# A change to a kernel

A Trainium2 kernel in raw Bass. Each change is traced through the code before it is run; then its result is given, and at the end why.

## The inputs

The reference program's inputs, by name, type and shape:

~~~text
x: float32 [8, 256, 128]
ctx_1024: float32 [8, 1601, 128]
mask_BxS2_bf0: bool [8, 1601]
g_xattn: float32 [1]
g_ffn: float32 [1]
L0_xattn_Wq: float32 [128, 1024]
L0_xattn_bq: float32 [1024]
L0_xattn_Wk: float32 [128, 1024]
L0_xattn_bk: float32 [1024]
L0_xattn_Wv: float32 [128, 1024]
L0_xattn_bv: float32 [1024]
L0_xattn_Wo: float32 [1024, 128]
L0_xattn_bo: float32 [128]
L0_ffn_W1: float32 [8, 128, 512]
L0_ffn_b1: float32 [8, 512]
L0_ffn_W2: float32 [8, 512, 128]
L0_ffn_b2: float32 [8, 128]
L0_ffn_Wr: float32 [128, 8]
L0_ffn_br: float32 [8]
~~~

## The kernel

This version passes the check below. Parts that the changes do not touch are left out, as marked.

~~~python
import concourse.bass as bass
from concourse import mybir
from contextlib import ExitStack
fp32 = mybir.dt.float32
bf16 = mybir.dt.bfloat16
i32 = mybir.dt.int32
u8 = mybir.dt.uint8
ALU = mybir.AluOpType
ACT = mybir.ActivationFunctionType
AX = mybir.AxisListType
P = 128
B, S, D = 8, 256, 128
SK = 1601
H, DK = 16, 64
E, F = 8, 512
QT = S // P
NT = B * QT
PAIRS = H // 2
FC = F // P
W3 = 3 * P
AHEAD = 3
SUMS = 2
SLOTS = 8
TSLOTS = 4
SCALE = DK ** -0.5
MASKED = -1e30 / SCALE
# ... lines 27 to 30 left out
FULL = SK // P
CAP = B * S + (QT + 1) * P
PADS = QT + 1
PADROW = E * CAP
ROW = 2 * D + 1
MT = (B * S + E * (P - 1)) // P
RING = 8
EARLY = ((B - 1) * S - E * (P - 1) + P - 1) // P
# ... lines 39 to 42 left out
NOBODY = 1 << 20
class Count:
    def __init__(self, engine, sem):
        self.engine, self.sem, self.base, self.n = engine, sem, 0, 0
    def up(self, instruction):
        instruction.then_inc(self.sem, 1)
        self.n += 1
    def wait(self):
        self.engine.wait_ge(self.sem, self.base + self.n)
    def enter(self, turn, each):
        self.fixed, self.base, self.n, self.each = self.base + self.n, self.base + self.n + turn * each, 0, each
    def leave(self, turns):
        assert self.n == self.each, (self.n, self.each)
        self.base, self.n = self.fixed + turns * self.each, 0
def settle(engine):
    engine.nop(nofuse=True)
def wait(engine, sem, value):
    if not isinstance(value, int) or value > 0:
        engine.wait_ge(sem, value)
def flamingo_layer(nc, x, ctx_in, mask, g_attn, g_ffn, wq, bq, wk, bk, wv, bv, wo, bo, w1, b1, w2, b2, wr, br, out):
    ctx = ExitStack()
    with ctx:
# ... lines 65 to 68 left out
        def sem(name):
            return ctx.enter_context(nc.semaphore(name))
        sorted_rows = nc.dram_tensor("sorted_rows", (PADROW + P, ROW), fp32, kind="Internal").ap()
        x_nat = sb("x_nat", [P, NT, D])
        ctx_nat = sb("ctx_nat", [P, NT, D])
        x_norm = sb("x_norm", [P, QT, D])
        ctx_now = sb("ctx_now", [P, QT, D])
        in_T = sb("in_T", [P, 2 * S])
        xT, cT = in_T[:, 0:S], in_T[:, S:2 * S]
        q_T = sb("q_T", [P, PAIRS, S])
        k_T = sb("k_T", [P, PAIRS, S])
        v_nat = sb("v_nat", [P, QT, H * DK])
        o_T = sb("o_T", [P, PAIRS, S])
# ... lines 82 to 90 left out
        mask_all = sb("mask_all", [P, B, S], u8)
        mask_rows = sb("mask_rows", [B, S], u8)
        mask_f = sb("mask_f", [B, S])
        blind = sb("blind", [B, S])
# ... lines 95 to 98 left out
        wq_s = sb("wq_s", [P, H * DK])
        wk_s = sb("wk_s", [P, H * DK])
        wv_s = sb("wv_s", [P, H * DK])
# ... lines 102 to 108 left out
        NB = 3 * PAIRS + E * FC
        bias_rows = sb("bias_rows", [NB, P])
        bias_T = sb("bias_T", [P, NB])
        relu_b1 = sb("relu_b1", [P, E, FC])
        relu_col = sb("relu_col", [P, E, FC, E])
        others_p = sb("others_p", [P, E])
        ones_f = sb("ones_f", [P, E])
# ... lines 116 to 121 left out
        ident = sb("ident", [P, P])
        before = sb("before", [P, P], bf16)
# ... lines 124 to 126 left out
        ctx_buf = sb("ctx_buf", [P, FULL + 1, D])
# ... lines 128 to 142 left out
        rows = sb("rows", [P, QT, ROW])
        token_ids = sb("token_ids", [P, NT], i32)
        x2_T = sb("x2_T", [P, S])
# ... lines 146 to 153 left out
        slot_i = sb("slot_i", [P, QT], i32)
        iota_i = sb("iota_i", [P, 64], i32)
# ... lines 156 to 158 left out
        pad_rows = sb("pad_rows", [P, PADS, ROW])
# ... lines 160 to 173 left out
        tile_expert = sb("tile_expert", [1, NTILES], i32)
        tile_row = sb("tile_row", [1, NTILES], i32)
        pad_at = sb("pad_at", [1, E], i32)
# ... lines 177 to 179 left out
        sel = sb("sel", [E, E, P])
        rest_all = sb("rest_all", [P, E, D])
        tile_in = sb("tile_in", [P, RING, ROW])
# ... lines 183 to 188 left out
        ps_s = [pb("ps_s0"), pb("ps_s1")]
# ... lines 190 to 197 left out
        ps_wvo, ps_blind = ps_w[:, 0:D], ps_w[:, S:S + QT * B]
        ps_mean, ps_y = ps_w[:, 0:P], ps_w[:, P:P + D]
        kv_banks, q_banks = [ps_t[0], ps_t[1], ps_o], [ps_q, ps_kv, ps_w]
        ps_x = ps_s
        ps_h = ps_t
        ps_out = [ps_o, ps_kv]
        ps_c = ps_kv[0:E, 0:D]
        ps_rest = ps_kv[0:E, D:2 * D]
        ps_all = [ps_kv, ps_w]
        ld_x = [sem(f"ld_x{b}") for b in range(2)]
        ld_c = [sem(f"ld_c{b}") for b in range(2)]
        ld_wq, ld_wk, ld_wv, ld_wo = sem("ld_wq"), sem("ld_wk"), sem("ld_wv"), sem("ld_wo")
        ld_bias, ld_small, ld_mask, ld_ffn = sem("ld_bias"), sem("ld_small"), sem("ld_mask"), sem("ld_ffn")
        ld_ctx = sem("ld_ctx")
        ident_ready, const_ready = sem("ident_ready"), sem("const_ready")
        tails_zero = sem("tails_zero")
        pool_chain, dve_chain = sem("pool_chain"), sem("dve_chain")
        biasT_done, biasT_ready = sem("biasT_done"), sem("biasT_ready")
        tg_ready, tgbo_ready = sem("tg_ready"), sem("tgbo_ready")
        xnorm_ready, ctxnow_ready = sem("xnorm_ready"), sem("ctxnow_ready")
        inT_done, inT_ready = sem("inT_done"), sem("inT_ready")
        first_cT_done, first_cT_ready = sem("first_cT_done"), sem("first_cT_ready")
# ... lines 220 to 225 stand in the diff
        pv_done, oT_kept = sem("pv_done"), sem("oT_kept")
        wo_done, x2_ready = sem("wo_done"), sem("x2_ready")
        residual_ready = sem("residual_ready")
        rows_ready, x2T_done, x2T_kept = sem("rows_ready"), sem("x2T_done"), sem("x2T_kept")
        logits_done, choice_ready, rank_done, slots_ready = (sem("logits_done"), sem("choice_ready"),
                                                             sem("rank_done"), sem("slots_ready"))
        scattered = sem("scattered")
# ... lines 233 to 249 left out
        out_stored = [sem(f"out_stored{r}") for r in range(RING)]
        block = ctx.enter_context(nc.Block())
        @block.sync
        def _(sp):
            x_v = x.rearrange("b (t p) d -> p b t d", p=P)
            c_v = ctx_in[:, 0:S, :].rearrange("b (t p) d -> p b t d", p=P)
            x_d = x_nat[:, :, :].rearrange("p (b t) d -> p b t d", t=QT)
# ... lines 257 to 270 stand in the diff
            sp.dma_start(bo_all[:, :], bo.partition_broadcast(P)).then_inc(ld_small, 16)
            sp.dma_start(br_all[:, :], br.partition_broadcast(P)).then_inc(ld_small, 16)
            sp.dma_start(wr_s[:, :], wr).then_inc(ld_small, 16)
            sp.dma_start(x_nat[:, QT:NT, :], x[1:B].rearrange("b (t p) d -> p (b t) d", p=P)).then_inc(ld_x[1], 16)
            for b in range(1, B):
                sp.dma_start(c_d[:, b], c_v[:, b]).then_inc(ld_c[1], 16)
            sp.dma_start(wo_s[:, :, :], wo.rearrange("(c p) d -> p c d", p=P)).then_inc(ld_wo, 16)
            sp.wait_ge(tails_zero, 1)
            sp.dma_start(ctx_buf[:, 0:FULL], ctx_in[0, 0:FULL * P, :].rearrange("(p j) d -> p j d", p=P)
                         ).then_inc(ld_ctx, 16)
            sp.dma_start(ctx_buf[0:TAIL, FULL], ctx_in[0, FULL * P:SK, :]).then_inc(ld_ctx, 16)
# ... lines 282 to 285 left out
            with sp.Fori(1, B) as b:
                sp.wait_ge(ctx_sum_ready, b)
                sp.dma_start(ctx_buf[:, 0:FULL], ctx_in[bass.ds(b, 1), 0:FULL * P, :].rearrange(
                    "o (p j) d -> p (o j) d", p=P)).then_inc(ld_ctx, 16)
                sp.dma_start(ctx_buf[0:TAIL, FULL:FULL + 1], ctx_in[bass.ds(b, 1), FULL * P:SK, :].rearrange(
                    "o p d -> p o d")).then_inc(ld_ctx, 16)
            sp.wait_ge(const_ready, CONSTS)
            sp.dma_start(sorted_rows[PADROW:PADROW + P, :], pad_rows[:, 0, :]).then_inc(padded, 16)
            sp.wait_ge(pad_ready, 1)
            for e in range(SP_PADS):
                at = sp.value_load(pad_at[0:1, e:e + 1], min_val=0, max_val=PADROW - PADS * P)
                sp.dma_start(sorted_rows[bass.ds(at, PADS * P), :].rearrange("(p t) n -> p t n", p=P),
                             pad_rows[:, :, :]).then_inc(padded, 16)
# ... lines 299 to 316 left out
        def _(pool):
            g = nc.gpsimd
            n = Count(pool, pool_chain)
            n.up(g.memset(ident[:, :], 0.0))
            n.wait()
            g.affine_select(out=ident[:, :], in_=ident[:, :], compare_op=ALU.not_equal, fill=1.0, base=0,
                            pattern=[[-1, P]], channel_multiplier=1).then_inc(ident_ready, 1)
            n.up(g.memset(causal[:, :], 0.0))
# ... lines 325 to 331 stand in the diff
                                fill=MASKED, base=0, pattern=[[-1, P]], channel_multiplier=1
                                ).then_inc(const_ready, 1)
            g.affine_select(out=before[:, :], in_=ones_b[:, :], compare_op=ALU.is_gt, fill=0.0, base=0,
                            pattern=[[1, P]], channel_multiplier=-1).then_inc(const_ready, 1)
            g.memset(mean_w[:, :], 1.0 / SK).then_inc(const_ready, 1)
            g.memset(ones_r[:, :], 1.0).then_inc(const_ready, 1)
            g.memset(relu_b1[:, :, :], 0.0).then_inc(const_ready, 1)
# ... lines 339 to 347 stand in the diff
            g.tensor_scalar(tile_f[:, :], iota_i[0:1, 0:NTILES], 1.0, None, ALU.mult).then_inc(const_ready, 1)
            g.tensor_scalar(steps_f[:, :], iota_i[0:1, 0:B * QT], float(P), None, ALU.mult
# ... lines 350 to 361 stand in the diff
                    settle(pool)
                for t, (lo, hi) in enumerate(((0, P), (P, W3))):
                    g.tensor_scalar(prob[:, slot, lo:hi], prob[:, slot, lo:hi], row_inv[:, slot, t:t + 1], 1.0,
                                    ALU.mult, ALU.mult).then_inc(prob_ready, 1)
            def sum_context(b):
                pool.wait_ge(ld_ctx, 32 * b + 32)
                g.tensor_tensor(ctx_buf[:, 0:6, :], ctx_buf[:, 0:6, :], ctx_buf[:, 6:12, :], ALU.add
                                ).then_inc(half_summed, 1)
                pool.wait_ge(half_summed, b + 1)
                g.tensor_tensor(ctx_buf[:, 9:12, :], ctx_buf[:, 0:3, :], ctx_buf[:, 3:6, :], ALU.add
                                ).then_inc(csum_ready, 1)
            def residual_of(b):
                wait(pool, x2_ready, 2 * b)
                pool.wait_ge(ld_x[1], 16)
                pool.wait_ge(y_kept, b + 1)
                g.tensor_tensor(residual[:, :, :], x_nat[:, bass.ds(b * QT, QT), :],
                                tg_bo[:, None, :].to_broadcast([P, QT, D]), ALU.add).then_inc(base_ready, 1)
# ... lines 379 to 383 left out
                g.tensor_tensor(residual[:, :, :], residual[:, :, :], blind_y[:, :, :], ALU.add
# ... lines 385 to 392 left out
            def batch(b, first=False, last=False):
                for j in range(PAIRS):
                    if not (last and j >= PAIRS - SUMS):
                        for h in range(2):
                            normalise(8 * b + j + SUMS, h, (2 * (j + SUMS) + h) % SLOTS)
# ... lines 398 to 408 left out
            for j in range(SUMS):
# ... lines 410 to 419 left out
            for e in range(SP_PADS, E):
                at = pool.value_load(pad_at[0:1, e:e + 1], min_val=0, max_val=PADROW - PADS * P)
                pool.dma_start(sorted_rows[bass.ds(at, PADS * P), :].rearrange("(p t) n -> p t n", p=P),
                               pad_rows[:, :, :]).then_inc(pool_padded, 16)
            out_rows = out.rearrange("b s d -> (b s) d")
            def store(tile, r):
                pool.wait_ge(out_ready, tile + 1)
                settle(pool)
                g.indirect_dma_start(
                    out=out_rows, out_offset=bass.IndirectOffsetOnAxis(
                        ap=tile_in[:, r, 2 * D:ROW].bitcast(i32), axis=0),
                    in_=tile_out[:, r, :], in_offset=None, bounds_check=B * S - 1, oob_is_err=False
# ... lines 432 to 443 left out
        def _(act):
            s = nc.scalar
            def context_now(b):
                act.wait_ge(ld_c[1], 16 * (B - 1))
                wait(act, inT_done, b)
                s.activation(ctx_now[:, :, :], ctx_nat[:, bass.ds(b * QT, QT), :], ACT.Copy
                             ).then_inc(ctxnow_ready, 1)
            def keep_inT(b):
                act.wait_ge(inT_done, b + 1)
                s.activation(in_T[:, :], ps_q[:, :], ACT.Copy).then_inc(inT_ready, 1)
            def keep_q(p, j, bank=ps_q):
                act.wait_ge(q_done, p + 1)
                s.activation(q_T[:, j, :], bank[:, 0:S], ACT.Identity,
                             bias=bias_T[:, j:j + 1]).then_inc(q_act, 1)
            def keep_kv(p, j, bank=ps_kv):
                act.wait_ge(kv_done, p + 1)
                s.activation(k_T[:, j, :], bank[:, 0:S], ACT.Identity,
                             bias=bias_T[:, PAIRS + j:PAIRS + j + 1]).then_inc(k_kept, 1)
                s.activation(v_nat[:, :, j * P:(j + 1) * P],
                             bank[:, S:2 * S].rearrange("p (t n) -> p t n", t=QT), ACT.Copy).then_inc(v_kept, 1)
            def keep_oT(b, p, j):
                act.wait_ge(pv_done, p + 1)
                wait(act, wo_done, b)
                s.activation(o_T[:, j, :], ps_o[:, 0:S], ACT.Identity,
                             bias=bias_T[:, 2 * PAIRS + j:2 * PAIRS + j + 1]).then_inc(oT_kept, 1)
            def exponential(p, h, slot):
                head = 2 * p + h
                act.wait_ge(max_ready, 2 * head + 2)
                wait(act, probT_done, head + 1 - SLOTS)
                for t, (lo, hi) in enumerate(((0, P), (P, W3))):
                    s.activation(prob[:, slot, lo:hi], masked[:, slot % 2, lo:hi], ACT.Exp,
                                 bias=neg_max[:, slot, t:t + 1], scale=-1.0,
                                 accum_out=row_sum[:, slot, t:t + 1]).then_inc(exp_done, 1)
            def keep_wvT(half):
                act.wait_ge(wvT_done, half + 1)
                s.activation(wv_T[:, half * (PAIRS // 2):(half + 1) * (PAIRS // 2), :],
# ... lines 480 to 492 left out
            def keep_x2T(b):
                act.wait_ge(x2T_done, b + 1)
                s.activation(x2_T[:, :], ps_w[:, S:2 * S], ACT.Copy).then_inc(x2T_kept, 1)
            def batch(b, first=False, last=False):
                for j in range(PAIRS):
# ... lines 498 to 501 left out
                    if not (last and j >= PAIRS - AHEAD):
                        for h in range(2):
                            exponential(8 * b + j + AHEAD, h, (2 * (j + AHEAD) + h) % SLOTS)
                    if not last:
                        if j > 0:
                            if Q_ON_ACT(j - 1):
                                keep_q(8 * (b + 1) + j - 1, j - 1)
# ... lines 509 to 518 left out
                    if last and j == REST_AT + 1:
                        keep_rest(0)
                        keep_rest(1)
                    if j == 0 and not last:
                        keep_inT(b + 1)
                if not last:
                    keep_kv(8 * (b + 1) + 7, 7)
            def keep_rest(half):
# ... lines 527 to 532 stand in the diff
            s.activation(bias_T[:, :], ps_w[:, 0:NB], ACT.Copy).then_inc(biasT_ready, 1)
            act.wait_ge(biasT_ready, 1)
            for j in range(PAIRS):
                if j == X_AT:
# ... lines 537 to 550 stand in the diff
            batch(B - 1, last=True)
            def keep_tileT(tile, r):
                act.wait_ge(tileT_done, tile + 1)
                s.activation(tile_T[:, r % 2, :], ps_x[r % 2][:, 0:P], ACT.Copy).then_inc(tileT_kept, 1)
            def keep_hidden(tile, r):
                act.wait_ge(h_done, tile + 1)
                for c in range(FC):
                    s.activation(hidden[:, r % 2, c * P:(c + 1) * P], ps_h[r % 2][:, c * P:(c + 1) * P], ACT.Relu,
# ... lines 559 to 588 left out
        def _(dve):
            v = nc.vector
            n = Count(dve, dve_chain)
            def inverse_root_step(step, a, y, t, final):
                n.wait()
                if step == 0:
                    n.up(v.tensor_scalar(y.bitcast(i32), a.bitcast(i32), -0.5, RS_MAGIC, ALU.mult, ALU.add))
# ... lines 596 to 599 left out
                else:
                    n.up(v.scalar_tensor_tensor(out=final if step == 9 else y, in0=t, scalar=1.5, in1=y,
                                                op0=ALU.add, op1=ALU.mult))
            def norm_stats(b):
                for t in range(b * QT, (b + 1) * QT):
                    n.up(v.bn_stats(stats[:, t, :], x_nat[:, t, :]))
            def norm_sums(b):
                n.wait()
                for t in range(b * QT, (b + 1) * QT):
                    n.up(v.bn_aggr(mv[:, t, :], stats[:, t, :]))
            def norm_scales(lo, hi, step):
                if step == 0:
                    n.wait()
                    n.up(v.tensor_scalar(rs_a[:, lo:hi], mv[:, lo:hi, 1], EPS, None, ALU.add))
                elif step < 11:
                    inverse_root_step(step - 1, rs_a[:, lo:hi], rs_y[:, lo:hi], rs_t[:, lo:hi], rstd[:, lo:hi])
                else:
                    n.wait()
                    n.up(v.scalar_tensor_tensor(out=nmr[:, lo:hi], in0=mv[:, lo:hi, 0], scalar=-1.0,
                                                in1=rstd[:, lo:hi], op0=ALU.mult, op1=ALU.mult))
            def normalise_x(b):
                wait(dve, inT_done, b)
                for t in range(QT):
                    i = b * QT + t
                    v.tensor_scalar(x_norm[:, t, :], x_nat[:, bass.ds(i, 1), :], rstd[:, bass.ds(i, 1)],
                                    nmr[:, bass.ds(i, 1)], ALU.mult, ALU.add).then_inc(xnorm_ready, 1)
            def mask_of(b):
                for lo, hi, keys in ((0, P, P), (P, W3, S)):
                    n.up(v.scalar_tensor_tensor(out=mask_now[:, lo:hi], in0=mask_all[:, bass.ds(b, 1), 0:keys],
                                                scalar=MASKED, in1=causal[:, lo:hi], op0=ALU.mult, op1=ALU.add))
                n.wait()
            def maximum(p, h, slot):
                head = 2 * p + h
                dve.wait_ge(scores_done, p + 1)
                wait(dve, exp_done, 2 * (head - 1))
                settle(dve)
                for t, (lo, hi) in enumerate(((0, P), (P, W3))):
                    v.tensor_tensor_reduce(out=masked[:, slot % 2, lo:hi], in0=ps_s[slot % 2][:, lo:hi],
                                           in1=mask_now[:, lo:hi], scale=-SCALE, scalar=FLOOR, op0=ALU.add,
                                           op1=ALU.min, accum_out=neg_max[:, slot, t:t + 1]).then_inc(max_ready, 1)
            def fix_sums(p, slot):
                dve.wait_ge(exp_done, 4 * p + 4)
                n.up(v.tensor_scalar(row_fix[:, slot:slot + 2, :], row_sum[:, slot:slot + 2, :], 1e-30, None,
                                     ALU.max))
            def invert_sums(p, slot):
                wait(dve, prob_ready, 4 * (p + 1) - 2 * SLOTS)
                n.wait()
                v.reciprocal(row_inv[:, slot:slot + 2, :], row_fix[:, slot:slot + 2, :]).then_inc(inv_ready, 1)
# ... lines 648 to 652 left out
            def keep_q(p, j, bank=ps_q):
                dve.wait_ge(q_done, p + 1)
                v.tensor_scalar(q_T[:, j, :], bank[:, 0:S], bias_T[:, j:j + 1], None, ALU.add).then_inc(q_dve, 1)
            def second_norm(b, step, bank=ps_w):
                a, y, t_ = rs_a[:, 0:QT], rs_y[:, 0:QT], rs_t[:, 0:QT]
                if step == 0:
# ... lines 659 to 661 left out
                    for t in range(QT):
                        v.scalar_tensor_tensor(out=rows[:, t, 0:D], in0=bank[:, t * D:(t + 1) * D],
                                               scalar=tg[:, 0:1], in1=residual[:, t, :], op0=ALU.mult, op1=ALU.add
                                               ).then_inc(x2_ready, 1)
                    n.up(v.tensor_copy(rows[:, :, 2 * D].bitcast(i32), token_ids[:, bass.ds(b * QT, QT)]))
# ... lines 667 to 675 left out
                elif step == 3:
                    n.wait()
                    n.up(v.tensor_scalar(a, mv2[:, :, 1], EPS, None, ALU.add))
                elif step < 14:
                    inverse_root_step(step - 4, a, y, t_, rstd2[:, :])
# ... lines 681 to 684 left out
                elif step == 15:
                    n.wait()
                    for t in range(QT):
                        v.tensor_scalar(rows[:, t, D:2 * D], rows[:, t, 0:D], rstd2[:, t:t + 1], nmr2[:, t:t + 1],
                                        ALU.mult, ALU.add).then_inc(rows_ready, 1)
            def choose(b, step):
                number = e_less[:, None, :].to_broadcast([P, QT, E])
                if step == 0:
                    dve.wait_ge(logits_done, b + 1)
                    n.up(v.tensor_tensor(logits[:, :, :], ps_lg, br_all[:, None, :].to_broadcast([P, QT, E]), ALU.add))
# ... lines 695 to 712 left out
            def place(b, step):
                if step == 0:
                    dve.wait_ge(rank_done, b + 1)
                    n.wait()
                    n.up(v.tensor_tensor(rank[:, :, :], ps_rk, next_row[:, None, :].to_broadcast([P, QT, E]), ALU.add))
                elif step == 1:
                    n.wait()
                    n.up(v.tensor_tensor(rank[:, :, :], rank[:, :, :], choice[:, :, :], ALU.mult))
                    n.up(v.tensor_tensor(next_row[:, :], next_row[:, :], ps_ct, ALU.add))
# ... lines 722 to 727 left out
            def sum_context(b):
                dve.wait_ge(csum_ready, b + 1)
                wait(dve, mean_done, b)
                v.reduce_sum(ctx_sum[:, :], ctx_buf[:, 9:13, :].rearrange("p j d -> p d j"), AX.X
                             ).then_inc(ctx_sum_ready, 1)
            def bias_columns(step):
                b1_T = bias_T[:, 3 * PAIRS:NB].rearrange("p (e c) -> p e c", e=E)
# ... lines 735 to 741 left out
            def tiles_so_far(extra):
                n.up(v.scalar_tensor_tensor(out=count_1[:, :], in0=next_row[0:1, :], scalar=float(extra),
                                            in1=region[0:1, :], op0=ALU.add, op1=ALU.subtract))
# ... lines 745 to 761 left out
            def first_rows(k0, k1):
                n.up(v.scalar_tensor_tensor(out=tab_f[:, 1, k0:k1], in0=tile_f[:, 0:k1 - k0], scalar=float(P),
                                            in1=tab_f[:, 1, k0:k1], op0=ALU.mult, op1=ALU.add))
            def early_table(step):
# ... lines 766 to 769 left out
                elif step == 1:
                    n.up(v.tensor_tensor_scan(tiles_to[:, :], ones_r[0:1, 0:E], tiles_e[:, :], 0.0, ALU.mult, ALU.add))
                    n.up(v.tensor_scalar(jump[:, :], tiles_e[:, :], -float(P), float(CAP), ALU.mult, ALU.add))
# ... lines 773 to 775 left out
                elif step == 3:
                    jumps_of(0, EARLY)
                    n.up(v.tensor_scalar(before_e[:, :], before_e[:, :], float(EARLY), None, ALU.add))
# ... lines 779 to 786 left out
                elif step == 6:
                    n.up(v.tensor_scalar(tile_row[:, 0:EARLY], tab_f[:, 1, 0:EARLY], float(PADROW), None, ALU.min))
                    n.up(v.tensor_scalar(jump_late[:, :], jump_late[:, :], float(P), float(CAP), ALU.mult, ALU.add))
                elif step == 7:
                    v.engine_nop().then_inc(early_table_ready, 1)
            def late_table(step):
# ... lines 793 to 797 left out
                elif step == 2:
                    n.up(v.tensor_tensor_scan(tiles_to[:, :], ones_r[0:1, 0:E], tiles_e[:, :], 0.0, ALU.mult, ALU.add))
                    n.up(v.scalar_tensor_tensor(out=jump[:, :], in0=tiles_e[:, :], scalar=-float(P),
                                                in1=jump_late[:, :], op0=ALU.mult, op1=ALU.add))
# ... lines 802 to 809 left out
                elif step == 7:
                    n.up(v.tensor_scalar(tile_row[:, EARLY:NTILES], tab_f[:, 1, EARLY:NTILES], start_late[0:1, 0:1],
                                         float(PADROW), ALU.add, ALU.min))
                elif step == 8:
                    v.engine_nop().then_inc(table_ready, 1)
            def between(b, j, at, first, last):
                here = 6 * j + at
                if first:
                    if here < 3 * (B - 2):
                        if here % 3 == 1:
                            norm_stats(2 + here // 3)
                        if here % 3 == 2:
                            norm_sums(2 + here // 3)
                    if 20 <= here < 32:
                        norm_scales(2 * QT, NT, here - 20)
# ... lines 825 to 839 left out
                if last and here == 36:
                    dve.wait_ge(empty_done, 1)
                    v.tensor_tensor(empty[:, :], ps_c, b2_s[:, :], ALU.add).then_inc(empty_kept, 1)
                if last and here == 41:
                    dve.wait_ge(rest_done, 1)
                    v.tensor_tensor(rest[:, :], ps_rest, b2_s[:, :], ALU.add).then_inc(rest_ready, 1)
# ... lines 846 to 848 left out
            def batch(b, first=False, last=False):
                for j in range(PAIRS):
                    p = 8 * b + j
                    ahead = not (last and j >= PAIRS - AHEAD)
                    if j == 0 and not last:
                        normalise_x(b + 1)
                    if not (last and j >= PAIRS - SUMS):
                        fix_sums(p + SUMS, 2 * (j + SUMS) % SLOTS)
                        invert_sums(p + SUMS, 2 * (j + SUMS) % SLOTS)
                    for h in range(2):
                        if ahead:
                            maximum(p + AHEAD, h, (2 * (j + AHEAD) + h) % SLOTS)
# ... lines 861 to 865 left out
                    if not last and j > 0 and not Q_ON_ACT(j - 1):
                        keep_q(8 * (b + 1) + j - 1, j - 1)
                    between(b, j, 4, first, last)
                    between(b, j, 5, first, last)
                    if j == PAIRS - AHEAD - 1 and not last:
                        dve.wait_ge(max_ready, 4 * 8 * (b + 1))
# ... lines 872 to 877 left out
                                                 ).then_inc(blind_ready, 1)
                if not last:
                    keep_q(8 * (b + 1) + 7, 7)
            dve.wait_ge(ld_x[0], 16)
            norm_stats(0)
            norm_sums(0)
            for step in range(12):
# ... lines 885 to 915 stand in the diff
            dve.wait_ge(const_ready, CONSTS)
            with dve.Fori(1, B - 1) as b:
                n.enter(b - 1, PER_BATCH)
                batch(b)
                n.leave(B - 2)
            batch(B - 1, last=True)
            def weights_of(tile, r, part):
# ... lines 923 to 929 left out
            def rest_to(tile, r, turn):
                dve.wait_ge(tile_loaded[r], 16 * turn + 16)
                v.scalar_tensor_tensor(out=tile_in[:, r, 0:D], in0=rest_all[:, bass.ds(expert, 1), :],
                                       scalar=tg[:, 1:2], in1=tile_in[:, r, 0:D], op0=ALU.mult, op1=ALU.add
                                       ).then_inc(based, 1)
            def finish(tile, r):
                dve.wait_ge(y2_done, tile + 1)
                dve.wait_ge(based, tile + 1)
                v.scalar_tensor_tensor(out=tile_out[:, r, :], in0=ps_out[r % 2][:, 0:D], scalar=tg[:, 1:2],
                                       in1=tile_in[:, r, 0:D], op0=ALU.mult, op1=ALU.add).then_inc(out_ready, 1)
# ... lines 940 to 989 left out
            for tile in range(MT - 2, MT):
                finish(tile, tile % RING)
        @block.tensor
        def _(pe):
            t_ = nc.tensor
            def mm(out_, lhsT, rhs, start=True, stop=True, loose=False):
                return t_.matmul(out_, lhsT, rhs, start=start, stop=stop, skip_group_check=loose)
# ... lines 997 to 1026 stand in the diff
                last.then_inc(kv_done, 1)
            def project_kv(b, j):
                p = 8 * b + j
                pe.wait_ge(k_kept, p)
                pe.wait_ge(v_kept, p)
                keys_and_values(j, ps_kv)
# ... lines 1033 to 1046 stand in the diff
                        mine = slice(h * DK, (h + 1) * DK)
                        last = mm(ps_s[h][:, t * P:t * S + (t + 1) * P - t * P], q_T[mine, j, t * P:(t + 1) * P],
                                  k_T[mine, j, 0:(t + 1) * P])
                last.then_inc(scores_done, 1)
            def transpose_probs(p, h, slot):
                head = 2 * p + h
                pe.wait_ge(prob_ready, 2 * head + 2)
                wait(pe, probT_kept, head - 1)
                for i in range(3):
                    last = t_.transpose(ps_t[slot % 2][:, i * P:(i + 1) * P], prob[:, slot, i * P:(i + 1) * P],
                                        ident[:, :])
                last.then_inc(probT_done, 1)
            def values(p, j):
# ... lines 1060 to 1062 left out
                for t in range(QT):
                    for h in range(2):
                        slot = (2 * j + h) % TSLOTS
                        last = mm(ps_o[h * DK:(h + 1) * DK, t * P:S],
                                  v_nat[:, t, (2 * j + h) * DK:(2 * j + h + 1) * DK],
                                  prob_T[:, slot, t * S:t * S + S - t * P], start=t == 0, stop=t == QT - 1)
# ... lines 1069 to 1079 left out
            def norm_transposes(b, upto):
                pe.wait_ge(rows_ready, 2 * b + 2)
                wait(pe, y_kept, upto)
                for t in range(QT):
                    last = t_.transpose(ps_w[:, S + t * P:S + (t + 1) * P], rows[:, t, D:2 * D], ident[:, :])
# ... lines 1085 to 1097 left out
            def wv_transposes(half):
                wait(pe, wvT_kept, half)
                for i in range(PAIRS // 2):
                    c = half * (PAIRS // 2) + i
                    last = t_.transpose(ps_w[:, i * P:(i + 1) * P], wv_s[:, c * P:(c + 1) * P], ident[:, :])
                last.then_inc(wvT_done, 1)
            def wv_through_wo():
                pe.wait_ge(wvT_kept, 2)
                pe.wait_ge(ld_wo, 16)
# ... lines 1107 to 1109 left out
                for t in range(QT):
                    last = t_.transpose(ps_blind[:, t * B:(t + 1) * B], blind[:, t * P:(t + 1) * P], ident[0:B, 0:B])
                last.then_inc(wvo_done, 1)
            def mean_of(b):
                pe.wait_ge(ctx_sum_ready, b + 1)
                wait(pe, x2_ready, 2 * b)
                mm(ps_mean, ctx_sum[:, :], mean_w[:, :]).then_inc(mean_done, 1)
            def mean_through_wvo(b):
                pe.wait_ge(mean_kept, b + 1)
                mm(ps_y, ctx_mean[:, :], wvo[:, :]).then_inc(y_done, 1)
# ... lines 1120 to 1127 stand in the diff
                              start=c + t == 0, stop=c == PAIRS - 1, loose=True)
                if c == PAIRS - 1:
                    last.then_inc(wo_done, 1)
            def rest_product():
                pe.wait_ge(empty_kept, 1)
                mm(ps_rest, others_p[0:E, :], empty[:, :]).then_inc(rest_done, 1)
            def rest_everywhere():
                pe.wait_ge(rest_ready, 1)
                pe.wait_ge(slots_ready, B - 1)
                for half in range(2):
                    for i in range(E // 2):
                        last = mm(ps_all[half][:, i * D:(i + 1) * D], sel[:, half * (E // 2) + i, :], rest[:, :])
# ... lines 1140 to 1151 left out
            def batch(b, first=False, last=False):
                for j in range(PAIRS):
                    p = 8 * b + j
                    if not (last and j >= PAIRS - AHEAD):
                        scores(p + AHEAD, (j + AHEAD) % PAIRS, b + (j + AHEAD) // PAIRS)
# ... lines 1157 to 1175 left out
                    if last:
                        for e in EMPTY_AT.get(j, ()):
# ... lines 1178 to 1199 left out
                    project_q(b + 1, 7)
                    project_kv(b + 1, 7)
            pe.wait_ge(ident_ready, 1)
            pe.wait_ge(ld_c[0], 16)
            for t in range(QT):
                last = t_.transpose(ps_s[0][:, t * P:(t + 1) * P], ctx_nat[:, t, :], ident[:, :])
            last.then_inc(first_cT_done, 1)
# ... lines 1207 to 1226 stand in the diff
                transpose_probs(0, h, h)
            batch(0, first=True)
            pe.wait_ge(ld_small, 16 * 5)
            with pe.Fori(1, B - 1) as b:
                batch(b)
            batch(B - 1, last=True)
            def tile_transpose(tile, r, turn):
                pe.wait_ge(tile_loaded[r], 16 * turn + 16)
                wait(pe, tileT_kept, tile - 1)
                t_.transpose(ps_x[r % 2][:, 0:P], tile_in[:, r, D:2 * D], ident[:, :]).then_inc(tileT_done, 1)
# ... lines 1237 to 1274 left out
                    first_product(tile, (EARLY + r) % RING)
                    tile_transpose(tile + 1, (EARLY + r + 1) % RING, i + (EARLY + r + 1) // RING)
                    pe.wait_ge(w2_ready, tile)
                    second_product(tile - 1, (EARLY + r - 1) % RING)
            pe.wait_ge(w2_ready, MT)
            second_product(MT - 1, (MT - 1) % RING)
def Q_ON_ACT(j):
# ... lines 1282 to 1288 stand in the diff
_INS = ['x', 'ctx_1024', 'mask_BxS2_bf0', 'g_xattn', 'g_ffn', 'L0_xattn_Wq', 'L0_xattn_bq', 'L0_xattn_Wk', 'L0_xattn_bk',
        'L0_xattn_Wv', 'L0_xattn_bv', 'L0_xattn_Wo', 'L0_xattn_bo', 'L0_ffn_W1', 'L0_ffn_b1', 'L0_ffn_W2', 'L0_ffn_b2',
        'L0_ffn_Wr', 'L0_ffn_br']
def kernel(**inputs):
    import numpy as np
    import concourse.bacc as bacc
    from concourse.bass_utils import run_bass_kernel_spmd
# ... lines 1296 to 1301 left out
    result = nc.dram_tensor("out_0", (B, S, D), fp32, kind="ExternalOutput").ap()
# ... lines 1303 to 1305 left out
~~~

## The check

Each version is built for the chip and then run in the instruction-level simulator with its race detector on. The run must end, and the outputs must be finite and agree with the reference within bounds. A version can fail by a data race, a semaphore race, a deadlock, NaN or inf, wrong values, a read of memory that it has not written, or a refusal by the build. The simulator fills memory that was never written with NaN and refuses most reads of bytes that still belong to an earlier tile.

## Change 1, to the kernel above

~~~diff
--- before.py
+++ after.py
@@ -220,6 +220,7 @@
         q_done, kv_done = sem("q_done"), sem("kv_done")
         k_kept, v_kept = sem("k_kept"), sem("v_kept")
         q_act, q_dve = sem("q_act"), sem("q_dve")
+        q_first = sem("q_first")
         scores_done, max_ready, exp_done = sem("scores_done"), sem("max_ready"), sem("exp_done")
         inv_ready, prob_ready = sem("inv_ready"), sem("prob_ready")
         probT_done, probT_kept = sem("probT_done"), sem("probT_kept")
@@ -257,14 +258,14 @@
             c_d = ctx_nat[:, :, :].rearrange("p (b t) d -> p b t d", t=QT)
             sp.dma_start(x_d[:, 0], x_v[:, 0]).then_inc(ld_x[0], 16)
             sp.dma_start(c_d[:, 0], c_v[:, 0]).then_inc(ld_c[0], 16)
-            sp.dma_start(wk_s[:, :], wk).then_inc(ld_wk, 16)
-            for i, (b_, n) in enumerate(((bq, PAIRS), (bk, PAIRS), (bv, PAIRS))):
-                sp.dma_start(bias_rows[i * PAIRS:i * PAIRS + n, :],
-                             b_.rearrange("(n p) -> n p", p=P)).then_inc(ld_bias, 16)
-            sp.dma_start(bias_rows[3 * PAIRS:NB, :], b1.rearrange("e (c p) -> (e c) p", p=P)).then_inc(ld_bias, 16)
-            sp.dma_start(wv_s[:, :], wv).then_inc(ld_wv, 16)
-            sp.dma_start(wq_s[:, :], wq).then_inc(ld_wq, 16)
-            sp.dma_start(mask_all[:, :, :], mask[:, 0:S].partition_broadcast(P)).then_inc(ld_mask, 16)
+            for half in range(2):
+                cols = slice(half * H * DK // 2, (half + 1) * H * DK // 2)
+                sp.dma_start(wk_s[:, cols], wk[:, cols]).then_inc(ld_wk, 16)
+                sp.dma_start(wv_s[:, cols], wv[:, cols]).then_inc(ld_wv, 16)
+                sp.dma_start(wq_s[:, cols], wq[:, cols]).then_inc(ld_wq, 16)
+                if half == 0:
+                    sp.dma_start(mask_all[:, 0, :], mask[0:1, 0:S].partition_broadcast(P)).then_inc(ld_mask, 16)
+            sp.dma_start(mask_all[:, 1:B, :], mask[1:B, 0:S].partition_broadcast(P)).then_inc(ld_mask, 16)
             sp.dma_start(mask_rows[:, :], mask[:, 0:S]).then_inc(ld_mask, 16)
             sp.dma_start(gates[:, 0:1], g_attn.partition_broadcast(P)).then_inc(ld_small, 16)
             sp.dma_start(gates[:, 1:2], g_ffn.partition_broadcast(P)).then_inc(ld_small, 16)
@@ -325,7 +326,6 @@
             n.up(g.memset(ones_b[:, :], 1.0))
             n.up(g.memset(ones_f[:, :], 1.0))
             n.up(g.memset(eye[:, :, :], 0.0))
-            n.up(g.memset(sel[:, :, :], 0.0))
             n.wait()
             for c0 in (0, 2 * P):
                 g.affine_select(out=causal[:, c0:c0 + P], in_=causal[:, c0:c0 + P], compare_op=ALU.is_ge,
@@ -339,9 +339,7 @@
             n.up(g.iota(iota_i[:, :], pattern=[[1, 64]], base=0, channel_multiplier=0))
             g.iota(token_ids[:, :], pattern=[[P, NT]], base=0, channel_multiplier=1).then_inc(const_ready, 1)
             g.memset(early_e[:, :], 0.0).then_inc(const_ready, 1)
-            n.up(g.memset(pad_rows[:, :, :], 0.0))
             n.wait()
-            g.memset(pad_rows[:, :, 2 * D:ROW].bitcast(i32), NOBODY).then_inc(const_ready, 1)
             g.tensor_scalar(e_less[:, :], iota_i[:, 0:E], -1000.0, None, ALU.add).then_inc(const_ready, 1)
             g.tensor_scalar(region[:, :], iota_i[:, 0:E], float(CAP), None, ALU.mult).then_inc(const_ready, 1)
             g.tensor_scalar(next_row[:, :], iota_i[:, 0:E], float(CAP), None, ALU.mult).then_inc(const_ready, 1)
@@ -350,12 +348,17 @@
                             ).then_inc(const_ready, 1)
             g.affine_select(out=eye[:, :, :], in_=eye[:, :, :], compare_op=ALU.not_equal, fill=1.0, base=0,
                             pattern=[[1, E], [-1, E]], channel_multiplier=0).then_inc(const_ready, 1)
+            g.affine_select(out=others_p[:, :], in_=ones_f[:, 0:E], compare_op=ALU.not_equal, fill=0.0, base=0,
+                            pattern=[[-1, E]], channel_multiplier=1).then_inc(const_ready, 1)
+            g.memset(ctx_buf[:, FULL, :], 0.0).then_inc(tails_zero, 1)
+            pool.wait_ge(max_ready, 1)
+            n.up(g.memset(sel[:, :, :], 0.0))
+            n.up(g.memset(pad_rows[:, :, :], 0.0))
+            n.wait()
             g.affine_select(out=sel[:, :, :], in_=sel[:, :, :], compare_op=ALU.not_equal,
                             fill=1.0, base=0, pattern=[[-1, E], [0, P]], channel_multiplier=1
                             ).then_inc(const_ready, 1)
-            g.affine_select(out=others_p[:, :], in_=ones_f[:, 0:E], compare_op=ALU.not_equal, fill=0.0, base=0,
-                            pattern=[[-1, E]], channel_multiplier=1).then_inc(const_ready, 1)
-            g.memset(ctx_buf[:, FULL, :], 0.0).then_inc(tails_zero, 1)
+            g.memset(pad_rows[:, :, 2 * D:ROW].bitcast(i32), NOBODY).then_inc(const_ready, 1)
             def normalise(p, h, slot):
                 if h == 0:
                     pool.wait_ge(inv_ready, p + 1)
@@ -527,6 +530,10 @@
                 act.wait_ge(rest_spread, half + 1)
                 s.activation(rest_all[:, half * (E // 2):(half + 1) * (E // 2), :],
                              ps_all[half][:, :].rearrange("p (e d) -> p e d", d=D), ACT.Copy).then_inc(rest_kept, 1)
+            for i, b_ in enumerate((bq, bk, bv)):
+                act.dma_start(bias_rows[i * PAIRS:(i + 1) * PAIRS, :],
+                              b_.rearrange("(n p) -> n p", p=P)).then_inc(ld_bias, 16)
+            act.dma_start(bias_rows[3 * PAIRS:NB, :], b1.rearrange("e (c p) -> (e c) p", p=P)).then_inc(ld_bias, 16)
             act.wait_ge(first_cT_done, 1)
             s.activation(cT, ps_s[0][:, 0:S], ACT.Copy).then_inc(first_cT_ready, 1)
             act.wait_ge(biasT_done, 1)
@@ -537,14 +544,11 @@
                     act.wait_ge(inT_done, 1)
                     s.activation(xT, ps_s[1][:, 0:S], ACT.Copy).then_inc(inT_ready, 1)
                 keep_kv(j, j, kv_banks[j % 3])
+                for ahead in EXP_AT.get(j, ()):
+                    for h in range(2):
+                        exponential(ahead, h, 2 * ahead + h)
             act.wait_ge(ld_small, 16 * 5)
             s.activation(tg[:, :], gates[:, :], ACT.Tanh).then_inc(tg_ready, 1)
-            for j in range(PAIRS):
-                if 3 <= j < 3 + AHEAD:
-                    for h in range(2):
-                        exponential(j - 3, h, 2 * (j - 3) + h)
-                if Q_ON_ACT(j):
-                    keep_q(j, j, q_banks[j % 3])
             batch(0, first=True)
             with act.Fori(1, B - 1) as b:
                 batch(b)
@@ -885,31 +889,43 @@
                 norm_scales(0, QT, step)
             n.wait()
             normalise_x(0)
-            dve.wait_ge(ld_mask, 16 * 2)
-            dve.wait_ge(const_ready, CONSTS)
+            dve.wait_ge(ld_mask, 16)
+            dve.wait_ge(const_ready, 2)
             mask_of(0)
             dve.wait_ge(biasT_ready, 1)
-            for j in range(PAIRS):
-                if j > 2:
-                    norm_scales(QT, 2 * QT, 2 * j - 6)
-                if 3 <= j < 3 + AHEAD:
-                    for h in range(2):
-                        maximum(j - 3, h, 2 * (j - 3) + h)
-                if not Q_ON_ACT(j):
-                    keep_q(j, j, q_banks[j % 3])
-                if j > 2:
-                    norm_scales(QT, 2 * QT, 2 * j - 5)
-                if 4 <= j < 4 + SUMS:
-                    fix_sums(j - 4, 2 * (j - 4))
-                    invert_sums(j - 4, 2 * (j - 4))
-                if j == 1:
-                    dve.wait_ge(ld_x[1], 16)
-                    norm_stats(1)
-                if j == 2:
-                    norm_sums(1)
+            def first_q(j):
+                dve.wait_ge(q_done, j + 1)
+                v.tensor_scalar(q_T[:, j, :], q_banks[j % 3][:, 0:S], bias_T[:, j:j + 1], None, ALU.add
+                                ).then_inc(q_first, 1)
+            def first_maximum(p):
+                for h in range(2):
+                    maximum(p, h, 2 * p + h)
+            def first_sums(p):
+                fix_sums(p, 2 * p)
+                invert_sums(p, 2 * p)
+            first_q(0)
+            first_maximum(0)
+            first_q(1)
+            dve.wait_ge(ld_x[1], 16)
+            norm_stats(1)
+            first_q(2)
+            first_maximum(1)
+            first_sums(0)
+            first_q(3)
+            norm_sums(1)
+            norm_scales(QT, 2 * QT, 0)
+            norm_scales(QT, 2 * QT, 1)
+            first_maximum(2)
+            first_sums(1)
+            for j in range(4, PAIRS):
+                first_q(j)
+                norm_scales(QT, 2 * QT, 2 * j - 6)
+                norm_scales(QT, 2 * QT, 2 * j - 5)
             for h in range(2):
                 norm_scales(QT, 2 * QT, 10 + h)
                 keep_probT(0, h, h)
+            dve.wait_ge(ld_mask, 16 * 3)
+            dve.wait_ge(const_ready, CONSTS)
             n.wait()
             batch(0, first=True)
             dve.wait_ge(ld_small, 16 * 5)
@@ -997,30 +1013,34 @@
             def input_transposes(b):
                 pe.wait_ge(xnorm_ready, 2 * b + 2)
                 pe.wait_ge(ctxnow_ready, b)
-                pe.wait_ge(q_act, 4 * b)
-                pe.wait_ge(q_dve, 4 * b)
+                all_q_kept(b - 1)
                 for t in range(QT):
                     t_.transpose(ps_q[:, t * P:(t + 1) * P], x_norm[:, t, :], ident[:, :])
                 for t in range(QT):
                     last = t_.transpose(ps_q[:, S + t * P:S + (t + 1) * P], ctx_now[:, t, :], ident[:, :])
                 last.then_inc(inT_done, 1)
+            def all_q_kept(b):
+                if isinstance(b, int) and b == 0:
+                    pe.wait_ge(q_first, PAIRS)
+                else:
+                    pe.wait_ge(q_act, 4 * b)
+                    pe.wait_ge(q_dve, 4 * b)
             def q_kept(b, j):
                 if Q_ON_ACT(j):
-                    pe.wait_ge(q_act, 4 * b + j // 2 + 1)
+                    pe.wait_ge(q_act, 4 * (b - 1) + j // 2 + 1)
                 else:
-                    pe.wait_ge(q_dve, 4 * b + j // 2 + 1)
+                    pe.wait_ge(q_dve, 4 * (b - 1) + j // 2 + 1)
             def project_q(b, j):
                 if j == 0:
                     pe.wait_ge(inT_ready, b + 1)
-                    pe.wait_ge(q_act, 4 * b)
-                    pe.wait_ge(q_dve, 4 * b)
+                    all_q_kept(b - 1)
                 else:
                     q_kept(b, j - 1)
                 mm(ps_q[:, 0:S], wq_s[:, j * P:(j + 1) * P], xT).then_inc(q_done, 1)
             def keys_and_values(j, bank, first=False):
                 mm(bank[:, 0:S], wk_s[:, j * P:(j + 1) * P], cT)
                 if first:
-                    pe.wait_ge(ld_wv, 16)
+                    pe.wait_ge(ld_wv, 16 + 16 * (j // (PAIRS // 2)))
                 for t in range(QT):
                     last = mm(bank[:, S + t * P:S + (t + 1) * P], cT[:, t * P:(t + 1) * P],
                               wv_s[:, j * P:(j + 1) * P])
@@ -1033,14 +1053,20 @@
             def first_kv(j):
                 wait(pe, k_kept, j - 2)
                 wait(pe, v_kept, j - 2)
-                keys_and_values(j, kv_banks[j % 3], j == 0)
+                if j % (PAIRS // 2) == 0:
+                    pe.wait_ge(ld_wk, 16 + 16 * (j // (PAIRS // 2)))
+                keys_and_values(j, kv_banks[j % 3], j % (PAIRS // 2) == 0)
             def first_q(j):
-                if j > 2:
-                    q_kept(0, j - 3)
+                if j % (PAIRS // 2) == 0:
+                    pe.wait_ge(ld_wq, 16 + 16 * (j // (PAIRS // 2)))
+                wait(pe, q_first, j - 2)
                 mm(q_banks[j % 3][:, 0:S], wq_s[:, j * P:(j + 1) * P], xT).then_inc(q_done, 1)
             def scores(p, j, b):
                 pe.wait_ge(k_kept, p + 1)
-                q_kept(b, j)
+                if isinstance(b, int) and b == 0:
+                    pe.wait_ge(q_first, j + 1)
+                else:
+                    q_kept(b, j)
                 wait(pe, max_ready, 4 * p)
                 for t in range(QT):
                     for h in range(2):
@@ -1120,8 +1146,7 @@
             def last_projection(c):
                 b = B - 1
                 if c == 0:
-                    pe.wait_ge(q_act, 4 * B)
-                    pe.wait_ge(q_dve, 4 * B)
+                    all_q_kept(b)
                 pe.wait_ge(oT_kept, 8 * b + c + 1)
                 for t in range(QT):
                     last = mm(ps_q[:, t * P:(t + 1) * P], o_T[:, c, t * P:(t + 1) * P], wo_s[:, c, :],
@@ -1207,20 +1232,31 @@
             pe.wait_ge(ld_bias, 16 * 4)
             t_.transpose(ps_w[:, 0:NB], bias_rows[:, :], ident[0:NB, 0:NB]).then_inc(biasT_done, 1)
             pe.wait_ge(first_cT_ready, 1)
-            pe.wait_ge(ld_wk, 16)
-            for j in range(PAIRS):
-                if j == X_AT:
-                    pe.wait_ge(xnorm_ready, QT)
-                    for t in range(QT):
-                        last = t_.transpose(ps_s[1][:, t * P:(t + 1) * P], x_norm[:, t, :], ident[:, :])
-                    last.then_inc(inT_done, 1)
+            def first_inputs():
+                pe.wait_ge(xnorm_ready, QT)
+                for t in range(QT):
+                    last = t_.transpose(ps_s[1][:, t * P:(t + 1) * P], x_norm[:, t, :], ident[:, :])
+                last.then_inc(inT_done, 1)
+            for j in range(X_AT):
                 first_kv(j)
-            pe.wait_ge(ld_wq, 16)
+            first_inputs()
+            first_kv(X_AT)
             pe.wait_ge(inT_ready, 1)
-            for j in range(PAIRS):
+            first_q(0)
+            scores(0, 0, 0)
+            first_kv(3)
+            first_q(1)
+            first_kv(4)
+            first_q(2)
+            scores(1, 1, 0)
+            first_kv(5)
+            first_q(3)
+            first_kv(6)
+            first_q(4)
+            scores(2, 2, 0)
+            first_kv(7)
+            for j in range(5, PAIRS):
                 first_q(j)
-                if 2 <= j < 2 + AHEAD:
-                    scores(j - 2, j - 2, 0)
             pe.wait_ge(const_ready, CONSTS)
             pe.wait_ge(v_kept, PAIRS)
             for h in range(2):
@@ -1282,7 +1318,8 @@
     return j % 2 == 0
 EMPTY_AT = {0: (0, 1), 1: (2, 3), 2: (4,), 3: (5,), 4: (6,), 5: (7,)}
 REST_AT = 6
-X_AT = 3
+X_AT = 2
+EXP_AT = {3: (0,), 6: (1,), 7: (2,)}
 LN_AT = 1
 CONSTS = 17
 PER_BATCH = 37
~~~

### Trace

1. The hunks, in order.
 - Semaphores: `q_first` is new.
 - SP: `wk_s`, `wv_s` and `wq_s` load in two column halves of 512, each half adding 16 to `ld_wk`, `ld_wv` or `ld_wq`. The mask loads as batch 0, then batches 1 to 7, then `mask_rows`, all on `ld_mask`. The bias loads leave SP.
 - Pool: `sel`, `pad_rows` and their `const_ready` increments move behind `pool.wait_ge(max_ready, 1)`. `others_p` and the `ctx_buf` tail come before it.
 - ACT: takes the bias DMAs. The first exponentials move into the `keep_kv` loop by `EXP_AT`. The first `keep_q` calls go.
 - DVE: waits `ld_mask` 16 and `const_ready` 2, keeps all eight first q tiles on `q_first`, and waits the full counts later.
 - PE: `q_act`/`q_dve` counts shift by one batch. Weight waits are split 16 and 32. Keys/values, q and scores are interleaved.
 - Constants: `X_AT` is 2, `EXP_AT` is new.

2. PE and DVE order at the start: does it deadlock? PE runs kv0, kv1, `first_inputs`, kv2, q0, scores 0, kv3, q1, kv4, q2, scores 1, kv5, q3, kv6, q4, scores 2, kv7, q5 to q7. ACT runs kv0, kv1, xT, kv2, kv3, exp 0, kv4, kv5, kv6, exp 1, kv7, exp 2.
 - kv3 needs `k_kept` 1. kv6 needs 4, which ACT reaches before exp 0. kv7 needs 5, which follows exp 0. Exp 0 needs `max_ready` 2 and 4, from scores 0 and `first_q(0)`, both earlier.
 - DVE's maximum for pair 1, head 2, waits `exp_done` 2 and head 3 waits 4; exp 0 gives 4.
 - Scores 2 waits `max_ready` 8, which pair 1 supplies.
 - Maximum 2 (heads 4 and 5) waits `exp_done` 6 and 8, from exp 1 after kv6, and kv6 is issued before scores 2.
 - `first_sums(1)` waits `exp_done` 8, given by exp 1.
 - DVE's `first_q(4)` follows maximum 2, and PE issued q4 before scores 2. q7 waits `q_first` 5. No cycle appears.

3. Are PSUM banks reused too early? kv bank j % 3 is refilled after `k_kept` and `v_kept` j-2, so kv3 waits for kv0's copy. q3 in `ps_q` waits `q_first` 1. q2 writes `ps_w`, which held the bias transpose, and its own wait is for 0, so none is issued. But scores 0 comes earlier in PE's order and waits `q_first` 1, and DVE passes `dve.wait_ge(biasT_ready, 1)` before that increment. `ps_s[1]` held xT until `inT_ready` 1, which PE waits for before scores 0. `ps_s[0]` is covered by `first_cT_ready`.

4. Do the shifted q counts agree? ACT and DVE now make no `q_act`/`q_dve` increments for batch 0, and four each per later batch. For b = 1, j = 0, the wait is `q_act` 4·0 + 0 + 1 = 1, the first later increment. In a middle turn, `input_transposes(b + 1)` calls `all_q_kept(b)`, 4b: for b = 3, 12, made by batches 1 to 3. The last projection calls `all_q_kept(7)`, 28 = 4·7. Batch 0 to 1 takes the integer branch, `q_first` 8. The counts meet.

5. Pool and DVE constants. Is `const_ready` 2 enough for `mask_of(0)`? Its first two increments are the two causal selects at c0 = 0 and 256, issued after `n.wait()` on the memset. All the increments come from Pool, whose queue the Trainium skill calls strict FIFO. `pool.wait_ge(max_ready, 1)` depends on DVE's maximum 0, which needs only count 2, not 17, so there is no circle. The moved `sel` and `pad_rows` memsets get their own `n.wait()`. Readers of the rest wait for `CONSTS`: PE before `transpose_probs`, SP before storing pad rows, DVE before `batch(0)`. The moves conserve 17: `sel` and `pad_rows` give their increments later and `others_p` stays.

6. DVE norms: scales steps run 0, 1, then 2j-6 and 2j-5 for j = 4 to 7, that is 2 to 9, then 10 and 11. `norm_stats(1)` follows `ld_x[1]`, and `norm_sums` opens with `n.wait()`. The order is complete. The bias loads on ACT are four DMAs, and PE waits for all of them with `pe.wait_ge(ld_bias, 16 * 4)`, a full total.

7. Split weight loads: which increments meet `ld_wk` 16? SP issues `wk` half 0 and, after `wv`, `wq` and the first mask row, `wk` half 1, with no wait between. Both add 16 to `ld_wk`. PE's `first_kv(0)` waits 16 + 16·(0 // 4) = 16, and the total reaches 32. The Trainium skill on DMA says that a DMA's 16 is made of separate +1 writes by engines finishing independently, and that when two DMAs in flight share one semaphore, a wait for the first 16 can be met partly by the second's early completions. So 15 engines of half 0 plus one of half 1 satisfy the wait, while one engine's eight partitions of `wk_s[:, 0:512]` are not landed.

8. Could something order the halves? One queue is no order: the same skill states that completion is not FIFO per issuing engine, and nothing orders DMAs across the 16 engines. SP issues everything in the loop back to back. The first SP wait printed, `sp.wait_ge(tails_zero, 1)`, comes long after both halves. Nothing between the two `wk` halves waits on `ld_wk`. Before the change, `ld_wk`, `ld_wv` and `ld_wq` had one DMA each, and `ld_bias`, `ld_small` and `ld_mask` were waited at their totals. `ld_x` and `ld_c` have separate semaphores for batch 0 and for the rest.

9. The same pattern recurs. `pe.wait_ge(ld_wv, 16 + ...)` at j = 0 and `pe.wait_ge(ld_wq, 16 + ...)` at j = 0 each wait for half of 32. `dve.wait_ge(ld_mask, 16)` waits for one of three DMAs, total 48, all issued without a wait between, before `mask_of(0)` reads `mask_all[:, 0]`. The waits for 32 and 48 are totals and close.

10. Operand shapes: `mask_all[:, 0, :]` is [128, 256], while the broadcast of `mask[0:1, 0:S]` may keep a unit dimension, [128, 1, 256]. The element counts agree at 256 per partition. The Trainium skill does not say whether the builder minds; this remains a small doubt. The half-column slices are 2 KiB runs per row, 128 partitions, legal for SP.

11. Weighing: the reordered start has no cycle found, and the banks and q counts close. The one open fault is partial waits on semaphores shared by DMAs in flight: `ld_mask`, `ld_wk`, `ld_wv` and `ld_wq`, of which DVE or PE meets one early. Each such wait can be met by different increments, whatever the timing of this run turns out to be; reading unlanded weights would be the consequence. The forecast is a semaphore race. The main way it is wrong is a checker that takes DMAs of one queue to complete in order.

Verdict before the run: it fails with a semaphore race (chance of passing: 23 in 100).

### Result

The version failed with a semaphore race.

~~~text
SemaphoreRace: PE (I-3645) waits for semaphore $105 ld_wk >= 16, which can be met by SP (I-54) (incremented it to 16) and also by SP (I-58) (incremented it to 32): on hardware the wait may pass after either.
~~~

## Trying a fix

Step 7 found this: the message's `ld_wk >= 16` is `first_kv(0)`'s wait, and I-54 and I-58 are SP's two halves. Step 9 adds `ld_wv`, `ld_wq` and `ld_mask`. Each half, and batch 0's mask, needs its own semaphore.

~~~diff
--- before.py
+++ after.py
@@ -222,4 +222,8 @@
         q_act, q_dve = sem("q_act"), sem("q_dve")
         q_first = sem("q_first")
+        wk_in = [ld_wk, sem("ld_wk_late")]
+        wv_in = [ld_wv, sem("ld_wv_late")]
+        wq_in = [ld_wq, sem("ld_wq_late")]
+        ld_mask_first = sem("ld_mask_first")
         scores_done, max_ready, exp_done = sem("scores_done"), sem("max_ready"), sem("exp_done")
         inv_ready, prob_ready = sem("inv_ready"), sem("prob_ready")
@@ -261,9 +265,9 @@
             for half in range(2):
                 cols = slice(half * H * DK // 2, (half + 1) * H * DK // 2)
-                sp.dma_start(wk_s[:, cols], wk[:, cols]).then_inc(ld_wk, 16)
-                sp.dma_start(wv_s[:, cols], wv[:, cols]).then_inc(ld_wv, 16)
-                sp.dma_start(wq_s[:, cols], wq[:, cols]).then_inc(ld_wq, 16)
+                sp.dma_start(wk_s[:, cols], wk[:, cols]).then_inc(wk_in[half], 16)
+                sp.dma_start(wv_s[:, cols], wv[:, cols]).then_inc(wv_in[half], 16)
+                sp.dma_start(wq_s[:, cols], wq[:, cols]).then_inc(wq_in[half], 16)
                 if half == 0:
-                    sp.dma_start(mask_all[:, 0, :], mask[0:1, 0:S].partition_broadcast(P)).then_inc(ld_mask, 16)
+                    sp.dma_start(mask_all[:, 0, :], mask[0:1, 0:S].partition_broadcast(P)).then_inc(ld_mask_first, 16)
             sp.dma_start(mask_all[:, 1:B, :], mask[1:B, 0:S].partition_broadcast(P)).then_inc(ld_mask, 16)
             sp.dma_start(mask_rows[:, :], mask[:, 0:S]).then_inc(ld_mask, 16)
@@ -890,5 +894,5 @@
             n.wait()
             normalise_x(0)
-            dve.wait_ge(ld_mask, 16)
+            dve.wait_ge(ld_mask_first, 16)
             dve.wait_ge(const_ready, 2)
             mask_of(0)
@@ -925,5 +929,5 @@
                 norm_scales(QT, 2 * QT, 10 + h)
                 keep_probT(0, h, h)
-            dve.wait_ge(ld_mask, 16 * 3)
+            dve.wait_ge(ld_mask, 16 * 2)
             dve.wait_ge(const_ready, CONSTS)
             n.wait()
@@ -1041,5 +1045,5 @@
                 mm(bank[:, 0:S], wk_s[:, j * P:(j + 1) * P], cT)
                 if first:
-                    pe.wait_ge(ld_wv, 16 + 16 * (j // (PAIRS // 2)))
+                    pe.wait_ge(wv_in[j // (PAIRS // 2)], 16)
                 for t in range(QT):
                     last = mm(bank[:, S + t * P:S + (t + 1) * P], cT[:, t * P:(t + 1) * P],
@@ -1055,9 +1059,9 @@
                 wait(pe, v_kept, j - 2)
                 if j % (PAIRS // 2) == 0:
-                    pe.wait_ge(ld_wk, 16 + 16 * (j // (PAIRS // 2)))
+                    pe.wait_ge(wk_in[j // (PAIRS // 2)], 16)
                 keys_and_values(j, kv_banks[j % 3], j % (PAIRS // 2) == 0)
             def first_q(j):
                 if j % (PAIRS // 2) == 0:
-                    pe.wait_ge(ld_wq, 16 + 16 * (j // (PAIRS // 2)))
+                    pe.wait_ge(wq_in[j // (PAIRS // 2)], 16)
                 wait(pe, q_first, j - 2)
                 mm(q_banks[j % 3][:, 0:S], wq_s[:, j * P:(j + 1) * P], xT).then_inc(q_done, 1)
~~~

Each weight half has one DMA on one semaphore and is waited at 16, its total, at j = 0 or 4. Batch 0's mask has its own 16, and `ld_mask` is waited at 32, its total again. Four semaphores are added. The risks are a left-out reader of these loads and a fault in the reordered start, such as a PSUM bank reused early in left-out lines, that the first message hid. The printed orders close, so passing is likelier. Chance of passing: 82 in 100.

The patched version passed the check.

The run confirms that giving `wk`, `wv`, `wq` and batch 0's mask their own semaphores clears the race and that no second fault was hidden behind it in this check; the patched version was not run on a chip. The patch cures the fault: each wait it touches asks for the full total of its semaphore. It keeps the split loads and the reordered start, and costs four semaphores. The message names `ld_wk` alone; the `wv`, `wq` and mask hunks rest on the same rule and were not tested alone.

## Why change 1 failed

The deciding rule is the one that the Trainium skill gives on DMA: when several DMAs are in flight together on one semaphore, a completion count tells that their data has landed only when it is the full count of all of them.

By the skill page the fault is real on a chip: the wait could pass early and PE could read weight partitions that have not landed. Not run on a chip. Before the change one DMA fed each weight semaphore, and the mask wait asked for its total, which protected these loads.

The trace in hindsight. The forecast was right. Step 7 decided it, step 8 excluded any order between the halves, and step 9 found the same fault on the other loads, to each of which the patched version gives a semaphore count of its own.

Recounted, these hold: the `q_act` counts 12 and 28 of step 4, the `exp_done` 4 and 8 and `max_ready` 8 of step 2, the mask total 48 of step 9 and the scale steps 2 to 9 of step 6.

The patched version bears on two doubts. It keeps `mask_all[:, 0, :]` with the same source, so the shape doubt of step 10 closes for the build, and it passes with the reordered start of steps 2 to 6. Step 11's reservation about a checker taking one queue's DMAs in order is settled by the message.

To carry over. When one load is split into several DMAs issued with no wait between, check each wait on their shared semaphore: unless it asks for the total of all of them, an increment of a later DMA can meet it.
